# A change to a kernel

A Trainium2 kernel in raw Bass. Each change is traced through the code before it is run; then its result is given, and at the end why.

## The inputs

From the reference program:

~~~python
kernel_name = 'mk_flamingo_gated_d2_seqx_r8_8a3694'
~~~

The reference program's inputs, by name, type and shape:

~~~text
x: float32 [8, 128, 256]
ctx_2048: float32 [8, 128, 256]
mask_BxS2_bk0: bool [8, 128]
g_xattn: float32 [2]
g_ffn: float32 [2]
L0_xattn_ssm_kernel: float32 [16, 256]
L0_xattn_D: float32 [16]
L0_ffn_gate_w: float32 [64, 256]
L0_ffn_mask_up_w: float32 [8, 256, 8]
L0_ffn_gate_proj_w: float32 [8, 176, 256]
L0_ffn_up_proj_w: float32 [8, 176, 256]
L0_ffn_down_proj_w: float32 [8, 256, 176]
L0_ffn_inv_map: int32 [8, 8]
L1_ffn_w_fc: float32 [640, 256]
L1_ffn_w_proj: float32 [256, 640]
~~~

## The kernel

This version passes the check below. Parts that the changes do not touch are left out, as marked.

~~~python
import numpy as np
import concourse.bass as bass
from concourse import mybir
F32, F32R, I32, U8 = mybir.dt.float32, mybir.dt.float32r, mybir.dt.int32, mybir.dt.uint8
ALU, ACT, AXX = mybir.AluOpType, mybir.ActivationFunctionType, mybir.AxisListType.X
P = 128
B, L = 8, 256
HEADS, HD = 16, 8
Q = 4
RQ = 2
RUNITS = B // RQ
NE, NG, GS = 64, 8, 8
NI = 176
GI = NG * NI
TILES = GI // P
CW = 2 * NI
NCH = GI // CW
NJ = 640
JT = NJ // P
TAPS = 5
YW = TAPS * HD
NKV = 3
KV_BY_DVE = [(0, 0)]
NPROD = 4
EXT = HD + TAPS - 1
ROWS = HD + 1
KPAD = 384
EPS = 1e-5
PART_TILES = [range(0, 4), range(4, 8), range(8, 11)]
NPART = len(PART_TILES)
WORDS = {"gate": 0, "up": 1}
TERNARY = ["fc", "proj"]
TOE_LOADS = [range(0, 2), range(2, 4), range(4, 8), range(8, 12), range(12, 16)]
UNITS = [range(0, 2), range(2, 4), range(4, 6), range(6, 7), range(7, 8)]
RING_LOADS = ["gate0", "gate1", "gate2", "up0", "up1", "up2", "down0", "down1"]
RING_LAST = {"gate0": ("turn_w", "gate", 1), "gate1": ("turn_w", "gate", 3), "gate2": ("turn_w", "gate", 5),
             "up0": ("turn_w", "up", 1), "up1": ("turn_w", "up", 3), "up2": ("turn_w", "up", 5),
             "down0": ("turn_down", 5), "down1": ("turn_down", 5)}
WARMS = [12, 0, 0]
KEEPS = [2, 1, 4, 2, 3, 1]
TIMES = {
    "weights": [-4492, -4480, -2066, -2061, -1755, -1687, -1214, -1195, -1096, -839, -794, -638, -627, -618, -618,
        -567, -486, -486, -257, -162, -82, 29, 186, 323, 323, 327, 449],
    "lows": [-592, -531, -399, -362, -190, -145, -58, -15],
    "consts": [-942],
    "onehot": [-23],
    "mu": [-1909, -1909],
    "mix1": [-1652, -1258, -340, -51, -5, -5],
    "kv0": [-4713, -3031, -2795, -1719, -1529],
    "conv0": [-5088, -4774, -4707, -4685, -4391, -2180, -2099, -1983, -1621, -1609, -1299, -1282, -1138, -1078,
        -950, -737],
    "gather0": [-2997, -2342, -1641, -1322, -1109, -1029, -471, -366],
    "att0": [-318, -20],
# ... lines 54 to 78 left out
def columns_of_part(c):
    return slice(P * PART_TILES[c].start, P * PART_TILES[c].stop)
def cut(c, size):
    cols = columns_of_part(c)
    edges = [cols.start] + [k for k in range(size, GI, size) if cols.start < k < cols.stop] + [cols.stop]
    return [(a // size, slice(a, b), slice(a - cols.start, b - cols.start)) for a, b in zip(edges, edges[1:])]
def make_schedule():
    def conv(half):
        return [[("conv", half, h)] + [("fold", half, h // 2)] * (h % 2) for h in range(HEADS)]
    def one_by_one(steps):
        return [[step] for step in steps]
    def router(r):
        return one_by_one((kind, "moe", r) if kind in ("stat", "norm") else (kind, r) for kind in (
            "stat", "norm", "turn_x", "logits", "top", "turn_top", "flat", "soft", "turn_soft"))
    def layer1(u):
        return one_by_one([("stat", "cross", u), ("norm", "cross", u), ("turn_0", u), ("scores", u), ("turn_p", u),
                           ("read", u), ("stat", "mlp", u), ("norm", "mlp", u), ("turn_1", u), ("hidden", u, 0),
                           ("hidden", u, 1), ("hidden", u, 2), ("out", u)])
    groups = HEADS // 2
    chains = {
        "weights": one_by_one(
            [("turn_w", "gate", p) for p in range(6)] + [("turn_w", "up", p) for p in range(6)] + [("turn_router",)] +
            [("mask_up", w, c) for w in ("gate", "up") for c in range(NCH)] + [("turn_down", p) for p in range(6)]),
        "lows": one_by_one(("mask_lo", w, c) for w in ("gate", "up") for c in range(NCH)),
        "consts": [[("consts",)]],
        "onehot": [[("onehot",)]],
# ... lines 105 to 114 left out
        "ternary": one_by_one(
            [("tern_abs", "fc"), ("tern_abs", "proj"), ("tern_sum", "fc"), ("tern_sum", "proj")] +
            [("tern_sign", name, part) for name in TERNARY for part in range(2)] +
            [("turn_fc", p) for p in range(3)] + [("turn_proj", p) for p in range(3)]),
        "chunks": one_by_one(("chunk", b, c) for b in range(B) for c in range(NPART)),
        "turns": one_by_one(("turn_a", b, c) for b in range(B) for c in range(NPART)),
        "downs": one_by_one(("down", b) for b in range(B)),
    }
    chains["keeps"] = one_by_one(("keep", k, n) for k, n in enumerate(KEEPS))
    chains.update((f"router{r}", router(r)) for r in range(RUNITS))
    chains.update((f"unit{u}", layer1(u)) for u in range(len(UNITS)))
    chains.update((f"low{u}", one_by_one(("hid_lo", u, jp) for jp in range(3))) for u in range(len(UNITS)))
    timed = []
    for name, pieces in chains.items():
        timed += [(t, len(timed) + k, piece) for k, (t, piece) in enumerate(zip(TIMES[name], pieces, strict=True))]
        assert TIMES[name] == sorted(TIMES[name])
    start = [("warm", WARMS[0]), ("stat", "mix", 0), ("turn_ctx", 0, 0), ("turn_ctx", 0, 1), ("norm", "mix", 0),
             ("kv", 0, 0), ("warm", WARMS[1]), ("turn_q", 0, 0), ("turn_q", 0, 1), ("kv", 0, 1), ("warm", WARMS[2]), ("kv", 0, 2)]
    return start + [step for _, _, piece in sorted(timed) for step in piece]
def check_order(schedule):
    at = {step: i for i, step in enumerate(schedule)}
    for r in range(RUNITS):
        for b in range(r * RQ, (r + 1) * RQ):
            assert at["flat", r] < at["chunk", b, 0]
    for b in range(B):
        for c in range(NPART):
            assert at["chunk", b, c] < at["turn_a", b, c]
        assert at["turn_a", b, NPART - 1] < at["down", b]
    for u, bs in enumerate(UNITS):
        assert at["down", bs[-1]] < at["stat", "cross", u]
        if u:
            for kind in ("turn_0", "scores", "turn_p", "read", "turn_1", "out"):
                assert at[kind, u - 1] < at[kind, u]
            assert at["out", u - 1] < at["hidden", u, 0]
        for jp in range(3):
            assert at["hidden", u, jp] < at["hid_lo", u, jp] < at["out", u]
            assert jp < 2 or at["hid_lo", u, jp - 2] < at["hidden", u, jp]
    assert at["mu_hi",] < at["mu_lo",] < at["mask_up", "gate", 0]
    assert at["consts",] < at["turn_att", 0, 0] and at["onehot",] < at["turn_top", 0]
    assert at["mask",] < at["scores", 0]
    for w in ("gate", "up"):
        for c in range(NCH):
            assert at["mask_up", w, c] < at["mask_lo", w, c] < at["turn_x", 0]
    assert at["tern_sum", "proj"] < at["out", 0]
    for half in range(2):
        assert at["gather", half, HEADS // 2 - 1] < at["turn_att", half, 0]
        for r in range(half * Q // RQ, (half + 1) * Q // RQ):
            assert at["turn_att", half, r % (Q // RQ)] < at["stat", "moe", r]
        for h in range(HEADS):
            assert at["conv", half, h] < at["gather", half, h // 2]
            if half or h >= 2 * NKV:
                assert at["kv", half, h // 2] < at["conv", half, h]
    assert at["conv", 0, HEADS - 1] < at["conv", 1, 0] and at["conv", 1, HEADS - 1] < at["stat", "moe", 2]
SCHEDULE = make_schedule()
check_order(SCHEDULE)
G0, U0, G1, U1, Y0, Y1, TR, DN = range(8)
def plan_psum():
# ... lines 172 to 175 left out
    uses, n_use, n_read = {}, [0] * 8, [0] * 8
    first_chunk = SCHEDULE.index(("chunk", 0, 0))
    conv_end = SCHEDULE.index(("gather", 1, HEADS // 2 - 1))
    tail = SCHEDULE.index(("down", B - 1))
    conv = 0
    held = {}
    def free_one(choice, n):
        while choice[n % len(choice)] in held.values():
            n += 1
        return n
    def use(key, bank, reads):
        uses[key] = (bank, n_use[bank], n_read[bank], reads)
        n_use[bank] += 1
        n_read[bank] += reads
    reads = {"turn_ctx": 2, "turn_q": 2, "turn_router": 2, "turn_w": 2, "mask_up": 1, "turn_down": 2, "tern_sum": 1,
             "turn_fc": 1, "turn_proj": 1, "turn_att": 1, "turn_x": 2, "logits": 1, "turn_top": 1, "flat": 3,
             "turn_soft": 1, "turn_0": 1, "turn_1": 2, "scores": 1, "turn_p": 1, "read": 1, "hidden": 1, "out": 1}
    by_batch = ("scores", "read", "out")
    for i, step in enumerate(SCHEDULE):
# ... lines 195 to 212 left out
        elif kind in reads:
# ... lines 214 to 220 left out
            elif i < conv_end:
                use(step, late[n_late % 2], n)
                n_late += 1
            else:
                use(step, mixed[n_mixed % 2], n)
                n_mixed += 1
    return uses
USES = plan_psum()
NORMS = [s[1:] for s in SCHEDULE if s[0] == "stat"]
assert NORMS == [s[1:] for s in SCHEDULE if s[0] == "norm"]
for stat, norm in zip(NORMS[2:], NORMS):
    assert SCHEDULE.index(("norm",) + norm) < SCHEDULE.index(("stat",) + stat)
assert NORMS.index(("mix", 1)) < NORMS.index(("moe", 0))
def batches_of(which, k):
    if which == "mix":
        return range(k * Q, (k + 1) * Q)
    return range(k * RQ, (k + 1) * RQ) if which == "moe" else UNITS[k]
def columns_of(r):
    half, i = divmod(r * RQ, Q)
    return half, slice(i * P, (i + RQ) * P)
def rows_normed(which, k):
    return sum(len(batches_of(*m)) for m in NORMS[:NORMS.index((which, k)) + 1] if by_scalar(*m) == by_scalar(which, k))
def by_scalar(which, k):
    return which == "moe" and k > 0
def scalar_norms(n):
    return sum(by_scalar(*m) for m in NORMS[:n])
def scaled_late(which):
    return which in ("cross", "mlp")
HIDDEN = [(u, j) for _, u, j in (s for s in SCHEDULE if s[0] == "hidden")]
def build(nc, x, ctx_rows, mask, g_xattn, g_ffn, kernel_rev, skip, gate_w, mask_up_w, gate_p, up_p, down_p, inv_map,
          w_fc, w_proj, out):
    at = [((nc.sbuf_base + 31) // 32) * 32]
    def region(size):
        start = at[0]
        at[0] += -(-size // 32) * 32
        assert at[0] <= nc.sbuf_usable_end, at[0] - nc.sbuf_usable_end
        return start
    def sb(name, shape, dt=F32, offset=None):
        size = int(np.prod(shape[1:])) * (1 if dt == U8 else 4)
        return nc.alloc_sbuf_tensor_at(name, shape, dt, offset=region(size) if offset is None else offset)
    x_res = sb("x_res", [P, B, L])
    ctx = sb("ctx", [P, B, L])
    ctx_ext = sb("ctx_ext", [P, 2, HEADS, 2, Q, EXT])
    w_split = sb("w_split", [P, 2, 2, 2, GI], F32R)
    d_split = sb("d_split", [P, TILES, 2, L], F32R)
    m_stack = sb("m_stack", [P, 2, GI], F32R)
    fc_at = region(4 * 2 * NJ)
    fc_t = sb("fc_t", [P, 2, NJ], F32R, fc_at)
    proj_at = region(4 * JT * L)
    proj_t = sb("proj_t", [P, JT, L], F32R, proj_at)
    def router_rows(r, start):
        return (sb(f"rt{r}", [P, 4, RQ * NE], F32, start), sb(f"top_t{r}", [NE, RQ * P], F32, start + 16 * RQ * NE))
    assert 4 * (4 * RQ * NE + RQ * P) <= 4 * 2 * NJ <= 4 * JT * L
    router_mem = [router_rows(0, fc_at), router_rows(1, proj_at)]
    xt_at = region(4 * 2 * 2 * 512)
    xt = [sb("xt0", [P, 2, 2, 512], F32R, xt_at)]
    half_m = sb("half_m", [P, 2, CW], F32R, xt_at)
    soft_at = region(4 * 2 * 512)
    soft_t = [sb("soft_t0", [P, 2, 512], F32R, soft_at)]
    mu4 = sb("mu4", [P, 2, 4, 4 * 32], F32R, soft_at)
    mix_mat = sb("mix_mat", [P, P], F32R)
    ring_at = region(4 * TILES * 2 * P)
    a_t = sb("a_t", [P, TILES, 2, P], F32R, ring_at)
    a_at = region(4 * GI)
    act = sb("act", [P, GI], F32, a_at)
    silu_at = region(4 * 2 * 4 * P)
    silu = sb("silu", [P, 2, 4 * P], F32, silu_at)
    ring = [sb(f"ring{k}", [P, GI], F32, ring_at + 4 * GI * k) for k in range(3)]
    assert ring_at + 12 * GI <= silu_at + 4 * 2 * 4 * P
    xn_at = region(4 * Q * L)
    xn = sb("xn", [P, Q, L], F32, xn_at)
    soft_parts = sb("soft_parts", [P, Q * 2, 4, 32], F32, xn_at)
    xn1 = sb("xn1", [P, 2, L])
    mixer_at = at[0]
    toe = sb("toe", [P, HEADS, 256])
    q_ext = sb("q_ext", [P, HEADS, 2 * Q, EXT])
    kv = sb("kv", [P, NKV, 4 * Q, TAPS, HD])
    prod = sb("prod", [P, NPROD, 2 * Q, ROWS, HD])
    fold_at = region(4 * 2 * 4 * Q * 4 * HD)
    fold = sb("fold", [P, 2, 4 * Q, HD, 4], F32, fold_at)
    lags = sb("lags", [HEADS, KPAD], F32, fold_at)
    lag_rows = nc.dram_tensor("lag_rows", (HEADS, KPAD), F32).ap()
    att = sb("att", [P, 2 * Q, HEADS, HD])
    mixer_end = at[0]
    at[0] = mixer_at
    xt.append(sb("xt1", [P, 2, 2, 512], F32R))
    soft_t.append(sb("soft_t1", [P, 2, 512], F32R))
    hid_at = region(4 * JT * 4 * P)
    hid_t = sb("hid_t", [P, JT, 2, 2 * P], F32R, hid_at)
    tern_w = sb("tern_w", [P, 2, 2 * NJ], F32, hid_at)
    x1t = sb("x1t", [P, 2, 2, 2 * P], F32R)
    qt = sb("qt", [P, 2, 2 * P])
    neg = sb("neg", [P, B * P])
    s_att = sb("s_att", [P, 2, P])
    tern_tmp = sb("tern_tmp", [P, NJ])
    pt = sb("pt", [P, 2 * P])
    relu_at = region(4 * 4 * 512)
    relu = sb("relu", [P, 2, 512], F32, relu_at)
    hsq = sb("hsq", [P, 2, 512], F32, relu_at + 4 * 2 * 512)
    router_mem += [router_rows(r, relu_at + (r - 2) * 4 * (4 * RQ * NE + RQ * P)) for r in (2, 3)]
    rts, top_t = zip(*router_mem)
    assert at[0] <= mixer_end, at[0] - mixer_end
    at[0] = mixer_end
    mask_words = sb("mask_words", [P, B * P // 4], I32)
    mask_sb = mask_words[:, :].bitcast(U8)
    ident = sb("ident", [P, P])
    ones = sb("ones", [P, P])
    router_w = sb("router_w", [NE, L])
    router_t = sb("router_t", [P, 2, 2, NE], F32R)
    mu = sb("mu", [P, 2, NE])
# ... lines 331 to 359 left out
    banks = [nc.alloc_psum_tensor(f"bank{k}", [P, 512], F32) for k in range(8)]
    filled = [nc.alloc_semaphore(f"filled{k}") for k in range(8)]
    drained = [nc.alloc_semaphore(f"drained{k}") for k in range(8)]
# ... lines 363 to 388 left out
    hid_sq, hid_hi, hid_lo = sem("hid_sq"), sem("hid_hi"), sem("hid_lo")
    dve_own, pool_own = sem("dve_own"), sem("pool_own")
    stored = sem("stored")
    mu_wide = mu[:, :, :].rearrange("p t (a c) -> p (t a) c", c=32).unsqueeze(2).broadcast_to([P, 4, 2, 32])
    def mu_blocks(part, low):
        return mu4[:, part, :, :].rearrange("p b (k two c) -> p b k two c", two=2, c=32)[:, :, :, low, :]
    def psum(key):
        return banks[USES[key][0]]
    def claim(eng, key):
        bank, _, before, _ = USES[key]
        if before:
            eng.wait_ge(drained[bank], before)
    def fill(ins, key):
        ins.then_inc(filled[USES[key][0]], 1)
    def wait_filled(eng, key):
        bank, n, _, _ = USES[key]
        eng.wait_ge(filled[bank], n + 1)
    def wait_drained(eng, key, reads=None):
        bank, _, before, n = USES[key]
        eng.wait_ge(drained[bank], before + (n if reads is None else reads))
    def drain(ins, key):
        ins.then_inc(drained[USES[key][0]], 1)
    def group_no(half, g):
        return half * (HEADS // 2) + g
    def view(t, offset, dims):
        whole = t[:]
        return bass.AP(whole.tensor, whole.offset + offset, [list(whole.ap[0])] + [list(d) for d in dims])
    def updates_of_x(eng, which, k):
        if which == "mix":
            eng.wait_ge(x_loaded[1] if k else x_begun, 16)
        elif which == "moe":
            half, p = divmod(k, Q // RQ)
            wait_drained(eng, ("turn_att", half, p))
        elif which == "cross":
            for b in batches_of(which, k):
                wait_drained(eng, ("down", b))
        else:
            wait_drained(eng, ("read", k))
    def wait_normed(eng, which, k):
        eng.wait_ge(scaled if by_scalar(which, k) else normed, rows_normed(which, k))
    def turned(eng, which, k):
        if which == "mix":
            for t in range(2):
                wait_filled(eng, ("turn_q", k, t))
        else:
            wait_filled(eng, ("turn_0" if which == "cross" else "turn_1", k))
    def extended(step):
        kind, half, t = step
        src = psum(step)[:, :].rearrange("p (q h i) -> p q h i", q=Q, h=HEADS)
        dst = (ctx_ext[:, half, :, t, :, :] if kind == "turn_ctx" else
               q_ext[:, :, t * Q:(t + 1) * Q, :]).rearrange("p h q e -> p q h e")
        return [(dst[:, :, :, d0:d0 + n], src[:, :, :, s0:s0 + n]) for d0, s0, n in ((0, 0, HD), (HD, 0, EXT - HD))]
    def make_kv(eng, half, g):
        n = group_no(half, g)
        if n >= NKV:
            hf, gg = divmod(n - NKV, HEADS // 2)
            for h in (2 * gg, 2 * gg + 1):
                wait_filled(eng, ("conv", hf, h))
        base = (half * HEADS + 2 * g) * 2 * Q * EXT
        return eng.tensor_tensor(kv[:, n % NKV], view(ctx_ext, base, [[EXT, 4 * Q], [0, TAPS], [1, HD]]),
                                 view(ctx_ext, base, [[EXT, 4 * Q], [1, TAPS], [1, HD]]), ALU.mult)
    def mixer_free(eng):
        eng.wait_ge(gathered, HEADS)
        for h in (HEADS - 2, HEADS - 1):
            wait_filled(eng, ("conv", 1, h))
        for p in range(2):
            wait_filled(eng, ("turn_att", 1, p))
    block = nc.Block()
    with block:
        @block.sync
        def _(sp):
            def rows_of(src, half):
                return src[half * Q:(half + 1) * Q].rearrange("b p l -> p b l")
            def ring_load(n):
                name = RING_LOADS[n]
                if n >= 3:
                    wait_filled(sp, RING_LAST[RING_LOADS[n - 3]])
                slot = ring[n % 3]
                if name[:-1] in ("gate", "up"):
                    src = (gate_p if name[0] == "g" else up_p).rearrange("g i h -> (g i) h")
                    r0 = 4 * int(name[-1])
                    n_t = min(4, TILES - r0)
                    src = src[r0 * P:(r0 + n_t) * P, :].rearrange("(r p) h -> p r h", p=P)
                    dst = slot[:, 0:n_t * L].rearrange("p (r h) -> p r h", h=L)
                else:
                    kt = int(name[-1])
                    src = down_p[:, kt * P:(kt + 1) * P, :].rearrange("g h i -> h g i")
                    dst = slot[:, :].rearrange("p (g i) -> p g i", i=NI)
                sp.dma_start(dst, src).then_inc(ring_loaded[n % 3], 16)
            sp.dma_start(x_res[:, 0:2, :], x[0:2].rearrange("b p l -> p b l")).then_inc(x_begun, 16)
            sp.dma_start(x_res[:, 2:Q, :], x[2:Q].rearrange("b p l -> p b l")).then_inc(x_loaded[0], 16)
            sp.dma_start(ctx[:, 0:Q, :], rows_of(ctx_rows, 0)).then_inc(ctx_loaded[0], 16)
            sp.wait_ge(lags_stored, 16)
            for k, hs in enumerate(TOE_LOADS):
                src = bass.AP(lag_rows.tensor, hs.start * KPAD, [[1, P], [KPAD, len(hs)], [1, 256]])
                sp.dma_start(toe[:, hs.start:hs.stop, :], src).then_inc(toe_loaded[k], 16)
                if k in (1, 2):
                    ring_load(k - 1)
            ring_load(2)
            sp.dma_start(gates[:, 0:2], g_xattn.partition_broadcast(P)).then_inc(small_loaded, 16)
            sp.dma_start(gates[:, 2:4], g_ffn.partition_broadcast(P)).then_inc(small_loaded, 16)
            sp.dma_start(inv_i[:, :], inv_map.rearrange("a b -> (a b)").partition_broadcast(NE)).then_inc(small_loaded, 16)
            ring_load(3)
            ring_load(4)
            sp.dma_start(ctx[:, Q:B, :], rows_of(ctx_rows, 1)).then_inc(ctx_loaded[1], 16)
            ring_load(5)
            sp.dma_start(x_res[:, Q:B, :], rows_of(x, 1)).then_inc(x_loaded[1], 16)
            for n in range(6, len(RING_LOADS)):
                ring_load(n)
            sp.dma_start(mask_words[:, :], mask.rearrange("b m -> (b m)").partition_broadcast(P)).then_inc(mask_loaded, 16)
            mixer_free(sp)
            sp.dma_start(tern_w[:, 0].rearrange("p (r h) -> p r h", h=L),
                         w_fc.rearrange("(r p) h -> p r h", p=P)).then_inc(tern_loaded[0], 16)
            sp.dma_start(tern_w[:, 1].rearrange("p (r j) -> p r j", j=NJ),
                         w_proj.rearrange("(r p) j -> p r j", p=P)).then_inc(tern_loaded[1], 16)
            for u, bs in enumerate(UNITS):
                wait_drained(sp, ("out", u))
                sp.dma_start(out[bs.start:bs.stop].rearrange("b p l -> p b l"),
                             x_res[:, bs.start:bs.stop, :]).then_inc(stored, 16)
            sp.wait_ge(stored, 16 * len(UNITS))
        SMALL = 16 * 4
        @block.tensor
        def _(pe):
            def split_product(dst, lhs, rhs, start, stop):
                for i, (a, b) in enumerate(((0, 0), (1, 0), (0, 1))):
                    last = pe.matmul(dst, lhs(a), rhs(b), start=start and i == 0, stop=stop and i == 2)
                return last
            def turn(key, pieces, waits=()):
                claim(pe, key)
                for k, (piece, rows, cols) in enumerate(pieces):
                    last = pe.transpose(psum(key)[0:cols, k * rows:(k + 1) * rows], piece, ident[0:rows, 0:rows])
                fill(last, key)
            pe.wait_ge(consts_made, 2)
            for step in SCHEDULE:
# ... lines 523 to 543 left out
                elif kind in ("turn_0", "turn_1"):
                    u = step[1]
                    wait_normed(pe, "cross" if kind == "turn_0" else "mlp", u)
                    turn(step, [(xn1[:, k, t * P:(t + 1) * P], P, P) for t in range(2) for k in range(len(UNITS[u]))])
                elif kind == "conv":
# ... lines 549 to 557 left out
                    def pairs(t):
                        return kv[:, g % NKV, (2 * (h % 2) + t) * Q:(2 * (h % 2) + t + 1) * Q].rearrange(
                            "p q d j -> p q (d j)")
# ... lines 561 to 683 left out
                elif kind == "turn_a":
                    _, b, c = step
                    wait_drained(pe, ("up", b, c))
                    turn(step, [(act[:, r * P:(r + 1) * P], P, P) for r in PART_TILES[c]])
                elif kind == "down":
# ... lines 689 to 693 left out
                    for r in range(TILES):
# ... lines 695 to 697 left out
                        if b == B - 1:
                            last = split_product(psum(step)[:, 0:L], lambda part: a_t[:, r, part, :],
                                                 lambda part: d_split[:, r, part, :], r == 0, r == TILES - 1)
                            continue
                        both = d_split[:, r, :, :].rearrange("p a c -> p (a c)")
# ... lines 703 to 724 left out
                    wait_drained(pe, ("turn_p", u))
                    claim(pe, step)
                    for k, b in enumerate(UNITS[u]):
                        last = pe.matmul(psum(step)[:, k * L:(k + 1) * L], pt[:, k * P:(k + 1) * P],
                                         ctx[:, b, :], start=True, stop=True)
                    fill(last, step)
                elif kind == "hidden":
                    _, u, jp = step
                    if u == 0 and jp == 0:
                        for p in range(3):
                            wait_drained(pe, ("turn_fc", p))
                    claim(pe, step)
                    n = P * len(UNITS[u])
                    for part in range(2):
                        wait_drained(pe, ("turn_1", u), part + 1)
                        for i, j in enumerate(range(2 * jp, min(2 * jp + 2, JT))):
                            for kt in range(2):
                                last = pe.matmul(psum(step)[:, i * n:(i + 1) * n],
                                                 fc_t[:, kt, j * P:(j + 1) * P], x1t[:, part, kt, 0:n],
                                                 start=part + i + kt == 0,
                                                 stop=part + kt == 2 and 2 * jp + i == min(2 * jp + 1, JT - 1))
                    fill(last, step)
                elif kind == "out":
                    u = step[1]
                    if u == 0:
                        for k in range(3):
                            wait_drained(pe, ("turn_proj", k))
                    claim(pe, step)
                    for k in range(len(UNITS[u])):
                        for j in range(JT):
                            if k == 0 and j % 2 == 0:
                                pe.wait_ge(hid_lo, 3 * u + j // 2 + 1)
                            for part in range(2):
                                last = pe.matmul(psum(step)[:, k * L:(k + 1) * L],
                                                 hid_t[:, j, part, k * P:(k + 1) * P],
                                                 proj_t[:, j, :], start=j + part == 0, stop=j + part == JT)
                    fill(last, step)
        @block.scalar
        def _(act_e):
            def copy(dst, src):
                return act_e.activation(dst, src, ACT.Copy)
            act_e.dma_start(skip_sb[:, :], skip.unsqueeze(1)).then_inc(lags_loaded, 16)
            act_e.dma_start(lags[:, :], kernel_rev).then_inc(lags_loaded, 16)
            act_e.wait_ge(consts_made, 1)
            copy(esum[:, 0, 0:1], ones[:, 0:1])
            act_e.wait_ge(lags_made, 1)
            act_e.dma_start(lag_rows, lags[:, :]).then_inc(lags_stored, 16)
            for step in SCHEDULE:
                kind = step[0]
                if kind == "consts":
                    act_e.wait_ge(small_loaded, SMALL)
                    act_e.activation(tg[:, :], gates[:, :], ACT.Tanh).then_inc(tanh_done, 1)
                elif kind == "mu_hi":
                    act_e.wait_ge(mu_loaded, 32)
                    for part in range(2):
                        copy(mu_blocks(part, 0), mu_wide).then_inc(mu4_made, 1)
                elif kind == "norm" and by_scalar(*step[1:]):
                    _, which, k = step
                    n = NORMS.index((which, k))
                    act_e.wait_ge(shift_made, scalar_norms(n + 1))
                    if which == "mix":
                        turned(act_e, "mix", 0)
                    else:
                        turned(act_e, "mix", 1)
                        if k >= Q // RQ:
# ... lines 790 to 797 left out
                elif kind in ("turn_ctx", "turn_q"):
# ... lines 799 to 801 left out
                    wait_filled(act_e, step)
                    if kind == "turn_q" and half == 1 and t == 0:
                        for h in (HEADS - 2, HEADS - 1):
                            wait_drained(act_e, ("conv", 0, h))
# ... lines 806 to 827 left out
                elif kind == "mask_up":
# ... lines 829 to 831 left out
                    if k >= 2:
                        wait_filled(act_e, [("mask_lo", w, cc) for w in WORDS for cc in range(NCH)][k - 2])
                    drain(copy(half_m[:, k % 2, :], psum(step)[:, 0:CW]), step)
                elif kind == "mask_lo":
                    _, which, c = step
# ... lines 837 to 843 left out
                elif kind == "turn_fc":
# ... lines 845 to 847 left out
                    wait_filled(act_e, step)
                    n = P * len(range(2 * p, min(2 * p + 2, JT)))
                    drain(copy(fc_t[:, :, 2 * p * P:2 * p * P + n],
                               psum(step)[:, 0:2 * n].rearrange("p (t c) -> p t c", t=2)), step)
                elif kind == "turn_proj":
                    p = step[1]
                    if p == 0:
                        wait_filled(act_e, ("turn_soft", 1))
                    wait_filled(act_e, step)
                    n = len(range(2 * p, min(2 * p + 2, JT)))
                    drain(copy(proj_t[:, 2 * p:2 * p + n, :],
                               psum(step)[:, 0:n * L].rearrange("p (r c) -> p r c", c=L)), step)
                elif kind == "turn_x":
                    r = step[1]
                    half, cols = columns_of(r)
                    if r == 0:
                        for w in WORDS:
                            wait_drained(act_e, ("mask_lo", w, NCH - 1))
                    elif r == Q // RQ:
                        mixer_free(act_e)
                    wait_filled(act_e, step)
                    drain(copy(xt[half][:, :, 0, cols], psum(step)[:, :].rearrange("p (t n) -> p t n", t=2)), step)
                elif kind == "turn_0":
                    u = step[1]
                    wait_filled(act_e, step)
                    if u:
                        wait_filled(act_e, ("scores", u - 1))
                    n = P * len(UNITS[u])
                    drain(copy(qt[:, :, 0:n], psum(step)[:, 0:2 * n].rearrange("p (t n) -> p t n", t=2)), step)
                elif kind == "turn_1":
                    u = step[1]
                    wait_filled(act_e, step)
                    if u:
                        wait_filled(act_e, ("hidden", u - 1, 2))
                    n = P * len(UNITS[u])
                    drain(copy(x1t[:, 0, :, 0:n], psum(step)[:, 0:2 * n].rearrange("p (t n) -> p t n", t=2)), step)
                elif kind == "top":
                    r = step[1]
                    act_e.wait_ge(shifted, r + 1)
                    act_e.activation(rts[r][:, 0, :], rts[r][:, 0, :], ACT.Exp).then_inc(router_exp, 1)
                elif kind == "turn_top":
                    r = step[1]
                    wait_filled(act_e, step)
                    drain(copy(top_t[r][:, :], psum(step)[0:NE, 0:RQ * P]), step)
                elif kind == "soft":
                    r = step[1]
                    act_e.wait_ge(soft_shifted, r + 1)
                    act_e.activation(rts[r][:, 1, :], rts[r][:, 1, :], ACT.Exp).then_inc(soft_exp, 1)
                elif kind == "turn_soft":
                    r = step[1]
                    half, cols = columns_of(r)
                    wait_filled(act_e, step)
                    drain(copy(soft_t[half][:, :, cols], psum(step)[:, :].rearrange("p (g n) -> p g n", g=2)), step)
                elif kind == "chunk":
                    _, b, c = step
                    n = b * NPART + c
                    w_cols = P * len(PART_TILES[c])
                    wait_filled(act_e, ("gate", b, c))
                    if n == 0:
                        wait_filled(act_e, ("turn_down", 5))
                    if n >= 2:
                        wait_drained(act_e, ("up", (n - 2) // NPART, (n - 2) % NPART))
                    drain(act_e.activation(silu[:, n % 2, 0:w_cols], psum(("gate", b, c))[:, 0:w_cols], ACT.Silu), ("gate", b, c))
                elif kind == "turn_a":
# ... lines 912 to 915 left out
                    r = PART_TILES[c]
                    drain(copy(a_t[:, r.start:r.stop, 0, :],
                               psum(step)[:, 0:len(r) * P].rearrange("p (r n) -> p r n", n=P)), step)
                elif kind == "scores":
# ... lines 920 to 924 left out
                elif kind == "turn_p":
                    u = step[1]
                    wait_filled(act_e, step)
                    if u:
                        wait_filled(act_e, ("read", u - 1))
                    n = P * len(UNITS[u])
                    drain(copy(pt[:, 0:n], psum(step)[:, 0:n]), step)
                elif kind == "hidden":
                    _, u, jp = step
                    n = HIDDEN.index((u, jp))
                    rows = P * len(UNITS[u])
                    j0, nj = 2 * jp, min(2, JT - 2 * jp)
                    wait_filled(act_e, step)
                    if n == 0:
                        wait_filled(act_e, ("flat", RUNITS - 1))
                        act_e.wait_ge(soft_made, RUNITS)
                    if n >= 2:
                        act_e.wait_ge(hid_sq, n - 1)
                    drain(act_e.activation(relu[:, n % 2, 0:nj * rows], psum(step)[:, 0:nj * rows], ACT.Relu), step)
                    wait_drained(act_e, step)
                    if jp == 0:
                        wait_filled(act_e, ("out", u - 1) if u else ("turn_proj", 2))
                    act_e.activation(hid_t[:, j0:j0 + nj, 0, 0:rows], relu[:, n % 2, 0:nj * rows].rearrange(
                        "p (j c) -> p j c", c=rows), ACT.Square).then_inc(hid_hi, 1)
        @block.vector
        def _(dve):
            own = [0]
            def mine(ins):
                own[0] += 1
                ins.then_inc(dve_own, 1)
                dve.wait_ge(dve_own, own[0])
            def residue(dst, key, src, hi, reads=1):
                wait_drained(dve, key, reads)
                drain(dve.tensor_tensor(dst, src, hi.bitcast(F32), ALU.subtract), key)
            dve.wait_ge(consts_made, 4)
            mine(dve.tensor_scalar(pidx[:, 1:2], pidx[:, 0:1], 3, 3, ALU.logical_shift_right, ALU.bitwise_and))
            mine(dve.tensor_copy(pidx_f[:, :], pidx[:, :]))
            for g in range(4):
                last = dve.tensor_scalar(ind[:, 0, g:g + 1], pidx_f[:, 1:2], float(g), None, ALU.is_equal)
            last.then_inc(ind_made, 1)
            pairs = [t[:, :].rearrange("p (n k c) -> p n k c", n=2, c=32) for t in (mix_mat, ident)]
            dve.tensor_tensor(pairs[0], pairs[1][:, :, ::-1, :], pairs[1], ALU.subtract).then_inc(mix_made, 1)
            for step in SCHEDULE:
                kind = step[0]
# ... lines 969 to 973 left out
                elif kind == "mu_lo":
                    dve.wait_ge(mu4_made, 2)
                    dve.tensor_tensor(mu_blocks(0, 1), mu_wide, mu_blocks(0, 0).bitcast(F32), ALU.subtract).then_inc(mu4_made, 1)
                elif kind == "stat":
                    _, which, k = step
                    n = NORMS.index((which, k))
                    rows = batches_of(which, k)
                    updates_of_x(dve, which, k)
                    if n >= 2 and scaled_late(NORMS[n - 2][0]):
                        dve.wait_ge(rstd_done, n - 1)
                    if n >= 2 and by_scalar(*NORMS[n - 2]):
                        dve.wait_ge(shift_made, scalar_norms(n - 1))
                    for i, b in enumerate(rows):
                        if n == 0 and i == 2:
                            dve.wait_ge(x_loaded[0], 16)
                        last = dve.bn_stats(stats[:, n % 2, i, :], x_res[:, b, :])
# ... lines 990 to 999 left out
                elif kind == "norm" and not by_scalar(*step[1:]):
# ... lines 1001 to 1016 left out
                    if scaled_late(which):
                        for i, b in enumerate(batches_of(which, k)):
                            dve.tensor_scalar(xn1[:, i, :], x_res[:, b, :], mv[:, n % 2, i, 0:1], None,
                                              ALU.subtract).then_inc(normed, 1)
                        continue
                    for i, b in enumerate(batches_of(which, k)):
# ... lines 1023 to 1080 left out
                elif kind == "turn_w":
# ... lines 1082 to 1084 left out
                    w = WORDS[which]
                    residue(w_split[:, w, :, 1, cols], step, psum(step)[:, 0:2 * n].rearrange("p (t c) -> p t c", t=2),
                            w_split[:, w, :, 0, cols])
                elif kind == "turn_down":
                    p = step[1]
                    n = len(range(2 * p, min(2 * p + 2, TILES)))
                    residue(d_split[:, 2 * p:2 * p + n, 1, :], step,
                            psum(step)[:, 0:n * L].rearrange("p (r c) -> p r c", c=L), d_split[:, 2 * p:2 * p + n, 0, :])
                elif kind == "tern_abs":
# ... lines 1094 to 1111 left out
                elif kind == "tern_sign":
                    _, name, part = step
                    k = TERNARY.index(name)
                    w = tern_w[:, k, part * NJ:(part + 1) * NJ]
                    dve.wait_ge(tern_low, 2 * k + part + 1)
                    dve.scalar_tensor_tensor(out=w, in0=w, scalar=tern[:, k, 2:3], in1=tern_tmp[:, :], op0=ALU.is_gt,
                                             op1=ALU.subtract).then_inc(tern_made, 1)
                elif kind == "mask":
                    dve.wait_ge(mask_loaded, 16)
                    mixer_free(dve)
                    mine(dve.tensor_reduce(valid[:, 0, :], mask_sb.rearrange("p (b m) -> p b m", b=B), AXX, ALU.max))
                    dve.tensor_scalar(valid[:, 1, :], valid[:, 0, :], tg[:, 1:2], None, ALU.mult).then_inc(valid_made, 1)
                    mine(dve.tensor_scalar(neg[:, :], mask_sb, -1.0, 1e30, ALU.add, ALU.mult))
                elif kind == "turn_x":
                    half, cols = columns_of(step[1])
                    residue(xt[half][:, :, 1, cols], step, psum(step)[:, :].rearrange("p (t n) -> p t n", t=2),
                            xt[half][:, :, 0, cols])
                elif kind == "turn_1":
                    n = P * len(UNITS[step[1]])
                    residue(x1t[:, 1, :, 0:n], step, psum(step)[:, 0:2 * n].rearrange("p (t n) -> p t n", t=2),
                            x1t[:, 0, :, 0:n])
                elif kind == "logits":
                    r = step[1]
                    if r == Q // RQ:
                        mixer_free(dve)
                    wait_filled(dve, step)
                    z = psum(step)[:, 0:RQ * 2 * NE].rearrange("p (q a e) -> p q e a", q=RQ, a=2)
                    r0 = rts[r][:, 0, :].rearrange("p (q e) -> p q e", q=RQ)
                    r1 = rts[r][:, 1, :].rearrange("p (q e) -> p q e", q=RQ)
                    drain(dve.tensor_reduce(r1, z, AXX, ALU.add), step)
                    wait_drained(dve, step)
                    mine(dve.tensor_reduce(nmax[:, 0:RQ], r1, AXX, ALU.max, negate=True))
                    dve.tensor_tensor(r0, r1, nmax[:, 0:RQ].unsqueeze(2).broadcast_to([P, RQ, NE]),
                                      ALU.add).then_inc(shifted, 1)
                elif kind == "top":
                    r = step[1]
                    v = [rts[r][:, k, :].rearrange("p (q e) -> p q e", q=RQ) for k in range(4)]
                    dve.wait_ge(router_exp, r + 1)
                    mine(dve.tensor_reduce(rsum[:, 0, 0:RQ], v[0], AXX, ALU.add))
# ... lines 1151 to 1157 left out
                    mine(last)
                    dve.tensor_tensor(v[3], v[1], v[2], ALU.subtract).then_inc(chosen, 1)
                elif kind == "flat":
                    r = step[1]
# ... lines 1162 to 1174 left out
                    dve.tensor_tensor(v1, v2, gmax[:, 0, 0:RQ * NG].unsqueeze(2).broadcast_to([P, RQ * NG, GS]),
                                      ALU.subtract).then_inc(soft_shifted, 1)
                elif kind == "soft":
                    r = step[1]
# ... lines 1179 to 1190 left out
                    dve.tensor_tensor(parts[:, :, 2:4, :].bitcast(F32R), src, parts[:, :, 0:2, :],
                                      ALU.subtract).then_inc(soft_made, 1)
                elif kind == "chunk":
                    _, b, c = step
                    n = b * NPART + c
                    wait_drained(dve, ("gate", b, c))
                    wait_filled(dve, ("up", b, c))
                    if n == 0:
                        wait_filled(dve, ("turn_down", 5))
# ... lines 1200 to 1233 left out
                elif kind == "read":
# ... lines 1235 to 1238 left out
                    for k, b in enumerate(bs):
                        drain(dve.scalar_tensor_tensor(out=x_res[:, b, :], in0=psum(step)[:, k * L:(k + 1) * L],
                                                       scalar=rv[:, u % 2, 1, k:k + 1], in1=x_res[:, b, :], op0=ALU.mult,
                                                       op1=ALU.add), step)
                elif kind == "hidden":
                    _, u, jp = step
                    n = HIDDEN.index((u, jp))
                    rows = P * len(UNITS[u])
                    w = min(2, JT - 2 * jp) * rows
                    wait_drained(dve, step)
                    if n == 0:
                        wait_filled(dve, ("flat", RUNITS - 1))
                        dve.wait_ge(soft_made, RUNITS)
                    if n >= 2:
                        dve.wait_ge(hid_lo, n - 1)
                    dve.tensor_tensor(hsq[:, n % 2, 0:w], relu[:, n % 2, 0:w], relu[:, n % 2, 0:w],
                                      ALU.mult).then_inc(hid_sq, 1)
                elif kind == "hid_lo":
                    _, u, jp = step
                    n = HIDDEN.index((u, jp))
                    rows = P * len(UNITS[u])
                    j0, nj = 2 * jp, min(2, JT - 2 * jp)
                    dve.wait_ge(hid_hi, n + 1)
                    dve.wait_ge(hid_sq, n + 1)
                    dve.tensor_tensor(hid_t[:, j0:j0 + nj, 1, 0:rows],
                                      hsq[:, n % 2, 0:nj * rows].rearrange("p (j c) -> p j c", c=rows),
                                      hid_t[:, j0:j0 + nj, 0, 0:rows].bitcast(F32), ALU.subtract).then_inc(hid_lo, 1)
                elif kind == "out":
                    u = step[1]
                    wait_filled(dve, step)
                    dve.wait_ge(gain_made, u + 1)
                    for k, b in enumerate(UNITS[u]):
                        drain(dve.scalar_tensor_tensor(out=x_res[:, b, :], in0=psum(step)[:, k * L:(k + 1) * L],
                                                       scalar=gain[:, u, k:k + 1], in1=x_res[:, b, :], op0=ALU.mult,
                                                       op1=ALU.add), step)
        @block.gpsimd
        def _(pool):
            pool.memset(ones[:, :], 1.0).then_inc(consts_made, 1)
            pool.iota(pidx[:, 0:1], pattern=[[0, 1]], base=0, channel_multiplier=1)
            pool.memset(mhalf[:, :], -0.5)
            pool.memset(minus1[:, :], -1.0)
            pool.wait_ge(consts_made, 1)
            pool.affine_select(out=ident[:, :], in_=ones[:, :], compare_op=ALU.is_equal, fill=0.0, base=0,
                               pattern=[[1, P]], channel_multiplier=-1).then_inc(consts_made, 1)
            pool.wait_ge(consts_made, 2)
# ... lines 1284 to 1288 left out
            for step in SCHEDULE:
                kind = step[0]
                if kind == "stat":
# ... lines 1292 to 1295 left out
                    if which == "cross":
                        pool.tensor_scalar(ve[:, n % 2, 0:rows], mv[:, n % 2, 0:rows, 1], EPS, float(L), ALU.add,
                                           ALU.mult).then_inc(pool_own, 1)
                    else:
                        pool.tensor_scalar(ve[:, n % 2, 0:rows], mv[:, n % 2, 0:rows, 1], EPS, None, ALU.add).then_inc(pool_own, 1)
                    pool.wait_ge(pool_own, n + 1)
                    if scaled_late(which):
                        pool.tensor_tensor(late[:, int(which == "mlp"), k, 0:rows], ve[:, n % 2, 0:rows],
                                           (minus1 if which == "mlp" else mhalf)[:, 0:rows], ALU.pow).then_inc(rstd_done, 1)
                    else:
                        users = [m for m in NORMS[n % 2:n:2] if not scaled_late(m[0])]
                        if users:
# ... lines 1308 to 1314 left out
                elif kind == "tern_sign":
# ... lines 1316 to 1318 left out
                    if k or part:
                        pool.wait_ge(tern_made, 2 * k + part)
                    pool.tensor_scalar(tern_tmp[:, :], tern_w[:, k, part * NJ:(part + 1) * NJ], tern[:, k, 3:4], None,
                                       ALU.is_lt).then_inc(tern_low, 1)
# ... lines 1323 to 1362 left out
def kernel(**inputs):
# ... lines 1364 to 1376 left out
    args = {n: nc.dram_tensor(f"in_{n}", v.shape, mybir.dt.from_np(v.dtype), kind="ExternalInput").ap()
            for n, v in arrays.items()}
    out = nc.dram_tensor("out_x", (B, P, L), F32, kind="ExternalOutput").ap()
# ... lines 1380 to 1383 left out
~~~

## The check

Each version is built for the chip and then run in the instruction-level simulator with its race detector on. The run must end, and the outputs must be finite and agree with the reference within bounds. A version can fail by a data race, a semaphore race, a deadlock, NaN or inf, wrong values, a read of memory that it has not written, or a refusal by the build. The simulator fills memory that was never written with NaN and refuses most reads of bytes that still belong to an earlier tile.

## Change 1, to the kernel above

~~~diff
--- before.py
+++ after.py
@@ -32,6 +32,7 @@
 TERNARY = ["fc", "proj"]
 TOE_LOADS = [range(0, 2), range(2, 4), range(4, 8), range(8, 12), range(12, 16)]
 UNITS = [range(0, 2), range(2, 4), range(4, 6), range(6, 7), range(7, 8)]
+LATE_UNIT = 3
 RING_LOADS = ["gate0", "gate1", "gate2", "up0", "up1", "up2", "down0", "down1"]
 RING_LAST = {"gate0": ("turn_w", "gate", 1), "gate1": ("turn_w", "gate", 3), "gate2": ("turn_w", "gate", 5),
              "up0": ("turn_w", "up", 1), "up1": ("turn_w", "up", 3), "up2": ("turn_w", "up", 5),
@@ -145,7 +146,11 @@
         if u:
             for kind in ("turn_0", "scores", "turn_p", "read", "turn_1", "out"):
                 assert at[kind, u - 1] < at[kind, u]
-            assert at["out", u - 1] < at["hidden", u, 0]
+            if u < LATE_UNIT:
+                assert at["out", u - 1] < at["hidden", u, 0]
+            else:
+                assert at["hidden", u - 1, 2] < at["hidden", u, 0] and at["hid_lo", u - 1, 2] < at["hid_lo", u, 0]
+                assert at["chunk", B - 1, NPART - 1] < at["turn_1", u]
         for jp in range(3):
             assert at["hidden", u, jp] < at["hid_lo", u, jp] < at["out", u]
             assert jp < 2 or at["hid_lo", u, jp - 2] < at["hidden", u, jp]
@@ -261,7 +266,8 @@
     x_res = sb("x_res", [P, B, L])
     ctx = sb("ctx", [P, B, L])
     ctx_ext = sb("ctx_ext", [P, 2, HEADS, 2, Q, EXT])
-    w_split = sb("w_split", [P, 2, 2, 2, GI], F32R)
+    split_at = region(4 * 8 * GI)
+    w_split = sb("w_split", [P, 2, 2, 2, GI], F32R, split_at)
     d_split = sb("d_split", [P, TILES, 2, L], F32R)
     m_stack = sb("m_stack", [P, 2, GI], F32R)
     fc_at = region(4 * 2 * NJ)
@@ -309,6 +315,10 @@
     hid_t = sb("hid_t", [P, JT, 2, 2 * P], F32R, hid_at)
     tern_w = sb("tern_w", [P, 2, 2 * NJ], F32, hid_at)
     x1t = sb("x1t", [P, 2, 2, 2 * P], F32R)
+    hid_late = [sb(f"hid_late{k}", [P, JT, 2, P], F32R, split_at + 4 * JT * 2 * P * k) for k in range(2)]
+    x1t_late = [sb(f"x1t_late{k}", [P, 2, 2, P], F32R, split_at + 4 * JT * 4 * P + 4 * 4 * P * k) for k in range(2)]
+    hid_of = [hid_t, hid_t, hid_t] + hid_late
+    x1t_of = [x1t, x1t, x1t] + x1t_late
     qt = sb("qt", [P, 2, 2 * P])
     neg = sb("neg", [P, B * P])
     s_att = sb("s_att", [P, 2, P])
@@ -740,7 +750,7 @@
                         for i, j in enumerate(range(2 * jp, min(2 * jp + 2, JT))):
                             for kt in range(2):
                                 last = pe.matmul(psum(step)[:, i * n:(i + 1) * n],
-                                                 fc_t[:, kt, j * P:(j + 1) * P], x1t[:, part, kt, 0:n],
+                                                 fc_t[:, kt, j * P:(j + 1) * P], x1t_of[u][:, part, kt, 0:n],
                                                  start=part + i + kt == 0,
                                                  stop=part + kt == 2 and 2 * jp + i == min(2 * jp + 1, JT - 1))
                     fill(last, step)
@@ -756,7 +766,7 @@
                                 pe.wait_ge(hid_lo, 3 * u + j // 2 + 1)
                             for part in range(2):
                                 last = pe.matmul(psum(step)[:, k * L:(k + 1) * L],
-                                                 hid_t[:, j, part, k * P:(k + 1) * P],
+                                                 hid_of[u][:, j, part, k * P:(k + 1) * P],
                                                  proj_t[:, j, :], start=j + part == 0, stop=j + part == JT)
                     fill(last, step)
         @block.scalar
@@ -878,9 +888,9 @@
                     u = step[1]
                     wait_filled(act_e, step)
                     if u:
-                        wait_filled(act_e, ("hidden", u - 1, 2))
+                        wait_filled(act_e, ("up", B - 1, NPART - 1) if u >= LATE_UNIT else ("hidden", u - 1, 2))
                     n = P * len(UNITS[u])
-                    drain(copy(x1t[:, 0, :, 0:n], psum(step)[:, 0:2 * n].rearrange("p (t n) -> p t n", t=2)), step)
+                    drain(copy(x1t_of[u][:, 0, :, 0:n], psum(step)[:, 0:2 * n].rearrange("p (t n) -> p t n", t=2)), step)
                 elif kind == "top":
                     r = step[1]
                     act_e.wait_ge(shifted, r + 1)
@@ -943,8 +953,9 @@
                     drain(act_e.activation(relu[:, n % 2, 0:nj * rows], psum(step)[:, 0:nj * rows], ACT.Relu), step)
                     wait_drained(act_e, step)
                     if jp == 0:
-                        wait_filled(act_e, ("out", u - 1) if u else ("turn_proj", 2))
-                    act_e.activation(hid_t[:, j0:j0 + nj, 0, 0:rows], relu[:, n % 2, 0:nj * rows].rearrange(
+                        wait_filled(act_e, ("up", B - 1, NPART - 1) if u >= LATE_UNIT else ("out", u - 1) if u else
+                                    ("turn_proj", 2))
+                    act_e.activation(hid_of[u][:, j0:j0 + nj, 0, 0:rows], relu[:, n % 2, 0:nj * rows].rearrange(
                         "p (j c) -> p j c", c=rows), ACT.Square).then_inc(hid_hi, 1)
         @block.vector
         def _(dve):
@@ -1128,8 +1139,8 @@
                             xt[half][:, :, 0, cols])
                 elif kind == "turn_1":
                     n = P * len(UNITS[step[1]])
-                    residue(x1t[:, 1, :, 0:n], step, psum(step)[:, 0:2 * n].rearrange("p (t n) -> p t n", t=2),
-                            x1t[:, 0, :, 0:n])
+                    residue(x1t_of[u][:, 1, :, 0:n], step, psum(step)[:, 0:2 * n].rearrange("p (t n) -> p t n", t=2),
+                            x1t_of[u][:, 0, :, 0:n])
                 elif kind == "logits":
                     r = step[1]
                     if r == Q // RQ:
@@ -1260,9 +1271,9 @@
                     j0, nj = 2 * jp, min(2, JT - 2 * jp)
                     dve.wait_ge(hid_hi, n + 1)
                     dve.wait_ge(hid_sq, n + 1)
-                    dve.tensor_tensor(hid_t[:, j0:j0 + nj, 1, 0:rows],
+                    dve.tensor_tensor(hid_of[u][:, j0:j0 + nj, 1, 0:rows],
                                       hsq[:, n % 2, 0:nj * rows].rearrange("p (j c) -> p j c", c=rows),
-                                      hid_t[:, j0:j0 + nj, 0, 0:rows].bitcast(F32), ALU.subtract).then_inc(hid_lo, 1)
+                                      hid_of[u][:, j0:j0 + nj, 0, 0:rows].bitcast(F32), ALU.subtract).then_inc(hid_lo, 1)
                 elif kind == "out":
                     u = step[1]
                     wait_filled(dve, step)
~~~

### Trace

1. The diff, in order.
 - `LATE_UNIT = 3` is added.
 - `check_order`: for u = 3, 4 `out(u-1) < hidden(u,0)` gives way to three weaker or different assertions.
 - Allocation: `w_split` gets a named start `split_at`. `hid_late` and `x1t_late` (two of each) alias it. `hid_of` and `x1t_of` are lists indexed by unit.
 - TensorE `hidden` reads `x1t_of[u]`, and `out` reads `hid_of[u]`.
 - ScalarE `turn_1` writes `x1t_of[u]` and for u >= 3 waits on `("up", 7, 2)`. ScalarE `hidden` writes `hid_of[u]` with the same wait at jp 0.
 - VectorE `turn_1` writes `x1t_of[u][:, 1]` and reads `x1t_of[u][:, 0]`. VectorE `hid_lo` uses `hid_of[u]`.

2. Bytes. GI = 8*176 = 1408. `w_split` holds 8*1408*4 = 45056 bytes per partition, and `region(4 * 8 * GI)` reserves the same. Each `hid_late` is 5*2*128*4 = 5120, at offsets 0 and 5120. `x1t_late` starts at 4*5*4*128 = 10240, each 2*2*128*4 = 2048, so the last byte is before 14336. The four do not overlap each other and lie inside `w_split`. No SBUF growth. Units 3 and 4 have one batch, so `0:n` with n = 128 and `0:rows` with rows = 128 fit the width P.

3. Can a late write overtake a gate or up matmul that reads `w_split`? The last MoE chunk is (7, 2). ScalarE waits on the fill of `("up", 7, 2)` before its copy for `turn_1` and before the first Square. The Trainium skill says matmuls complete in program order, so that fill covers earlier matmuls; the order of gate and up inside the chunk is in left-out lines, but ScalarE's own `chunk` branch already waits for `("gate", 7, 2)`. VectorE's residue follows ScalarE's drain through `wait_drained(dve, key, 1)`, and `hid_lo` follows `hid_hi`. This closes for the buffers named correctly.

4. Does the new wait hang? ScalarE at `turn_1` 3 needs the fill of `("up", 7, 2)`. The new assertion puts `chunk(7,2)` before `turn_1` 3 in the schedule. `TIMES` is not altered by the diff, so the schedule is the old one. Whether it meets that assertion depends on left-out numbers.

5. Removed waits. The old `turn_1` wait on `hidden(u-1,2)` protected the shared `x1t`. Unit 3 now writes `x1t_late[0]` and unit 4 `x1t_late[1]`, so no earlier reader exists except `w_split`'s. The old jp 0 wait on `out(u-1)` protected `hid_t`, and the late buffers are likewise single-use. Slots of `relu` and `hsq`: hidden(4,0) has n = 12, and VectorE waits `hid_lo >= 11`. The new assertions alone would not place hid_lo(3,1), the 11th increment, before it. The unchanged schedule still has out(3) before hidden(4,0), and hid_lo(3,2) before out(3), so the wait is met.

6. TensorE `out` for unit 4 waits on `hid_lo` 13, 14, 15. Increments come from VectorE alone, in order, and hid_lo(3,2) precedes hid_lo(4,0). The index `3 * u + j // 2 + 1` stays valid.

7. Name of the unit in each branch. TensorE `hidden` has `_, u, jp = step`, and `out` has `u = step[1]`. ScalarE `turn_1` has `u = step[1]`, and `hidden` unpacks u. VectorE `hid_lo` unpacks u. The VectorE `turn_1` branch reads:
 `n = P * len(UNITS[step[1]])`
 `residue(x1t_of[u][:, 1, :, 0:n], ...)`
 No line in this branch assigns `u`. It is whatever the last VectorE branch that assigns it left.

8. Is it a NameError at the first trip? For unit 0, `read` 0 comes first, and its printed lines use `rv[:, u % 2, 1, k:k + 1]`, so u exists. For units 0, 1, 2 every value 0 to 2 selects the same `x1t`. A stale value is harmless there.

9. Unit 3. The value is right only if, after `read` 3, no VectorE `hidden`, `hid_lo` or `out` of unit 2 occurs before `turn_1` 3. Unit 4 likewise needs no such step of unit 3 after `read` 4. `check_order` says only out(3) < hidden(4,0); it leaves hid_lo(3,*) and out(3) free to fall between read(4) and turn_1(4). Each unit is its own timed chain, and `low{u}` is a further one, so interleaving is what the schedule is built for. Between read and turn_1 lie the statistics and the subtraction on VectorE, during which TensorE has room for the previous unit's matmuls. The `TIMES` that decide it are left out.

10. Following the stale case at `turn_1` 4 with u = 3. ScalarE writes `x1t_late[1][:, 0]`. VectorE subtracts `x1t_late[0][:, 0]`, unit 3's high part, from unit 4's PSUM and writes `x1t_late[0][:, 1]`. The drain count is still made, so TensorE proceeds. It reads `x1t_late[1][:, 1]`, at byte 12288 + 1024 = 13312 of `w_split`. With t = 1, part 0 spanning 11264 to 16896, these are finite high parts of gate weights. They are written bytes, ordered long before, so neither NaN nor an unwritten read follows. The hidden activations of batch 7 gain a product with weights, far above a rounding residue.

11. Would a race come first? If out(3) is the stale-maker, VectorE has waited for its fill, and all reads of `x1t_late[0]` by hidden(3,*) are over, so no race. If an early hidden(3,0) or an early unit 2 step left the value, TensorE may still be reading the buffer that VectorE overwrites, a possible race. A late `hid_lo` or `out` step gives wrong values only.

12. Weighing. Space, the alias with `w_split`, the hidden-slot counts and ScalarE's waits close. The open fault is the unassigned `u` in VectorE's `turn_1`, which bites when a VectorE `hidden`, `hid_lo` or `out` of the previous unit lies between read and turn_1 of unit 3 or 4. That is likely but rests on left-out times. The forecast is finite wrong values for a late batch. A race ranks second, a failing order assertion third. Should it pass, the riskiest access is this same residue, saved only by `read` being the last branch to set `u`.

Verdict before the run: it gives wrong values (chance of passing: 40 in 100).

### Result

The version read memory that it had not written, or went out of bounds.

~~~text
RuntimeError: Attempt to read data for sbuf tensor x1t_late0_89 (id: 46) accessed memory that's potentially conflicting with
  - w_split_52 (line 265, 
~~~

## Trying a fix

Steps 7 and 9 found it: the unset `u` in VectorE's `turn_1`. The name `x1t_late0` points to unit 3, whose low half likely went to `x1t`. Step 10 erred: bytes last written through `w_split` are refused, not read as finite weights. The message is cut after line 265.

~~~diff
--- before.py
+++ after.py
@@ -1139,5 +1139,6 @@
                             xt[half][:, :, 0, cols])
                 elif kind == "turn_1":
-                    n = P * len(UNITS[step[1]])
+                    u = step[1]
+                    n = P * len(UNITS[u])
                     residue(x1t_of[u][:, 1, :, 0:n], step, psum(step)[:, 0:2 * n].rearrange("p (t n) -> p t n", t=2),
                             x1t_of[u][:, 0, :, 0:n])
~~~

With `u = step[1]`, VectorE writes the low half into the buffer whose high half ScalarE has just filled, so both parts read by `hidden` are written under its name. No wait, count or byte of space changes. The remaining risk is a second fault in the alias with `w_split`, such as a gate or up read not covered by the fill of `("up", 7, 2)`; the left-out chunk order decides that, and it looks unlikely. Chance of passing: 91 in 100.

The patched version passed the check.

The pass confirms the unset `u` as the fault, and the patch, not run on a chip, cures it: VectorE picks the buffer from its own step. It adds no order and gives up no part of the change. Which stale value it was rests on the left-out `TIMES`. The printed code shows no other branch to mend.

## Why change 1 failed

The deciding rule stands with the check: most reads of bytes that still belong to an earlier tile are refused, however finite they are. Before the change one `x1t` served all units, so a stale index could not choose a wrong buffer.

A chip would be harmed (not run): by the code's data flow the low part is missing or wrong, and in the likely case high parts of gate weights enter the product.

The trace in hindsight. Steps 7 and 9 reached the right line. Step 10 followed only unit 4 with `u` = 3 and concluded from "They are written bytes" that no refused read follows. The check looks at the tile under which bytes were written, so even step 10's own case ends as a refused read before values are compared.

Unit 3 with `u` = 2 fell under step 9's condition, but step 11 weighed it only for a race or wrong values. Its "gives wrong values only" for a late `hid_lo` or `out` step is false for the same reason, and step 12's ranking leaves the refused read out.

Step 8 called units 0 to 2 harmless for values 0 to 2 and did not ask whether a 3 could be left there. The printed assertions order `read` against `read` and `turn_1` against `turn_1`, but do not put `read` 3 after `turn_1` 2.

Step 9 also cited out(3) before hidden(4,0) as a `check_order` rule; the change drops that assertion for u >= 3. The alias with `w_split` and ScalarE's waits, which steps 2 and 3 closed, held in the run of the patched version.

To carry over. When one buffer becomes a list indexed by unit, check that every branch using the index assigns it from its own step. Where the new buffers alias an older tensor, a write sent to the wrong entry leaves the right entry unwritten under its name, so ask that before asking about values.
